# A change to a kernel

A Trainium2 kernel in raw Bass. Each change is traced through the code before it is run; then its result is given, and at the end why.

## The inputs

From the reference program:

~~~python
kernel_name = 'mk_audio_tower_d1_tok_audfeat768_r4_3a4d3a'
~~~

The reference program's inputs, by name, type and shape:

~~~text
x: float32 [8, 750, 192]
L0_tok_w_dw: float32 [192, 1, 7]
L0_tok_b_dw: float32 [192]
L0_tok_w_pw: float32 [192, 192, 1]
L0_tok_b_pw: float32 [192]
L0_tok_gamma: float32 [192]
L0_tok_beta: float32 [192]
L0_attn_w_qkv: float32 [192, 768]
L0_attn_temp: float32 [12, 1]
L0_attn_w_out: float32 [768, 192]
L0_attn_b_out: float32 [192]
L0_ffn_g1: float32 [192]
L0_ffn_b1: float32 [192]
L0_ffn_g2: float32 [192]
L0_ffn_b2: float32 [192]
L0_ffn_Wr: float32 [192]
L0_ffn_br: float32 []
L0_ffn_Wq: float32 [192, 192]
L0_ffn_bq: float32 [192]
L0_ffn_Wk: float32 [192, 192]
L0_ffn_bk: float32 [192]
L0_ffn_Wv: float32 [192, 192]
L0_ffn_bv: float32 [192]
L0_ffn_Wo: float32 [192, 192]
L0_ffn_bo: float32 [192]
L0_ffn_Wm: float32 [192, 192]
L0_ffn_bm: float32 [192]
L0_ffn_W1: float32 [192, 768]
L0_ffn_bf1: float32 [768]
L0_ffn_W2: float32 [768, 192]
L0_ffn_bf2: float32 [192]
~~~

## The kernel

This version passes the check below. Parts that the changes do not touch are left out, as marked.

~~~python
import concourse.bass as bass
from concourse import mybir
from contextlib import ExitStack
B, S, D, K = 8, 750, 192, 7
N = S // 2
P, T = 125, 3
C, CT = 96, 2
H1, IT = 12, 6
KF = N // 2 + 1
KL = D // 2 + 1
DV = D + 2
NE = N + 1
SEL = int(round(0.15 * N))
Q = 64
EPS = 1e-5
class Signal:
    def __init__(self, sem, per_batch):
        self.sem, self.per_batch = sem, per_batch
    def of(self, b, j=None):
        return self.sem, b * self.per_batch + (self.per_batch if j is None else j)
    def before(self, b, j=None):
        j = self.per_batch if j is None else j
        return self.sem, b * self.per_batch + (j - self.per_batch)
def audio_tower(nc, dram, out):
    fp32, bf16, fp32r = mybir.dt.float32, mybir.dt.bfloat16, mybir.dt.float32r
    ALU, ACT, AX = mybir.AluOpType, mybir.ActivationFunctionType, mybir.AxisListType
    with ExitStack() as ctx:
        def sb(name, shape, dt=fp32):
            return ctx.enter_context(nc.sbuf_tensor(name, shape, dt))
        def signal(name, per_batch=1):
            return Signal(ctx.enter_context(nc.semaphore(name)), per_batch)
# ... lines 32 to 38 left out
        w_qkv = sb("w_qkv_sb", [C, 2, CT, IT * 128], fp32r)
# ... lines 40 to 44 left out
        w_k = sb("w_k_sb", [C, 2, CT, D], fp32r)
        b_k = sb("b_k_sb", [C, CT])
        w_v = sb("w_v_sb", [C + 1, 2, CT, DV], fp32r)
        w_q = sb("w_q_sb", [C + 1, CT, D])
        w_o = sb("w_o_sb", [C + 1, CT, D])
        w_m = sb("w_m_sb", [C + 1, CT, D])
        w_mp = sb("w_mp", [C + 1, 2, CT, D], fp32r)
# ... lines 52 to 57 left out
        w_1 = sb("w_1_sb", [C, 2, CT, IT * 128], fp32r)
# ... lines 59 to 66 left out
        n2T = sb("n2T", [C, 2, CT, NE], fp32r)
# ... lines 68 to 70 left out
        scratch = sb("scratch", [128, 2, CT * NE])
        fc = scratch[0:C, 0].rearrange("c (t n) -> c t n", n=NE)
        fs = scratch[0:C, 1].rearrange("c (t n) -> c t n", n=NE)
        sines = even[:, :, 0:KL]
        xh = even
        xhT = sb("xhT", [C, 2, CT, NE], fp32r)
# ... lines 77 to 80 left out
        w_s = sb("w_s", [128, IT, NE])
        w_sq = sb("w_sq", [128, IT, NE])
# ... lines 83 to 85 left out
        lg = sb("lg", [128, NE])
        lgm = sb("lgm", [128, 4])
        pi = sb("pi", [128, NE])
        pi_high = sb("pi_high", [128, NE], fp32r)
        pi_parts = sb("pi_parts", [128, NE], fp32r)
        u = w_sq
        junk = sb("junk", [128, 2, NE])
# ... lines 93 to 98 left out
        nT = sb("nT", [C + 1, 2, CT, NE], fp32r)
        kT = sb("kT", [C, CT, NE])
        v = sb("v", [P, T, D])
        sexp = sb("sexp", [P, T])
        less = sb("less", [P, T, NE], bf16)
        putT = sb("putT", [Q, NE])
# ... lines 105 to 115 left out
        probs = sb("probs", [128, IT, NE])
        head_sel32 = probs[:, :, 0:128]
        w_k32 = kT[:].rearrange("c t n -> c (t n)")[:, 0:CT * D].rearrange("c (t d) -> c t d", d=D)
        w_v32 = v[0:C + 1].rearrange("c t n -> c (t n)")[:, 0:CT * (D + 1)].rearrange("c (t d) -> c t d", d=D + 1)
        probsT = sb("probsT", [P, IT, T, 128])
        spreader = sb("spreader", [128, IT, 32])
        cx0 = sb("cx0", [C, CT, Q])
        cx1 = sb("cx1", [C, CT, Q])
# ... lines 124 to 129 stand in the diff
        gelu = sb("gelu", [128, IT, NE])
        res_f = sb("res_f", [P, T, D])
        y_out = res_f
        xb = ctx.enter_context(nc.psum_tensor("xb", [128, 2, 512], fp32))
        yb = ctx.enter_context(nc.psum_tensor("yb", [128, 2, 512], fp32))
        zb = ctx.enter_context(nc.psum_tensor("zb", [128, 4, 512], fp32))
        taps_in = signal("taps_in", 16)
        first_in = signal("first_in", 16)
        x_ready = signal("x_ready", 16)
        dft_in = signal("dft_in", 16)
        norm_in = signal("norm_in", 16)
        qkv_in = signal("qkv_in", 16)
        head_in = signal("head_in", 16)
# ... lines 143 to 149 stand in the diff
        fa_ready, fcs_done = signal("fa_ready"), signal("fcs_done")
        y_ready, sines_done, spec_done = signal("y_ready", 2), signal("sines_done"), signal("spec_done")
        bn1, ag1, ve1, rs1 = signal("bn1"), signal("ag1"), signal("ve1"), signal("rs1")
        lnt_done, h0_done = signal("lnt_done", T), signal("h0_done", T)
        bn2, ag2, ve2, rs2 = signal("bn2"), signal("ag2"), signal("ve2"), signal("rs2")
        xh_done, xhT_ready, xhT_high, xhT_done = signal("xh_done", T), signal("xhT_ready"), signal("xhT_high", CT), signal("xhT_done", CT)
        qkv_ready, sq_done = signal("qkv_ready", IT), signal("sq_done", IT)
# ... lines 157 to 189 left out
        w1_ready, gelu_done = signal("w1_ready", IT), signal("gelu_done", IT)
        w2_ready, y_done, stored = signal("w2_ready", 2), signal("y_done", 2), signal("stored", 16)
# ... lines 192 to 196 left out
        def pieces(dst, name, cols=slice(None)):
            dst = dst if isinstance(dst, bass.AP) else dst[:]
            n = dst.shape[0]
            cut = n - n % 16
            src = dram[name]
            return [(dst[r0:r1, cols], src[r0:r1, cols]) for r0, r1 in ((0, cut), (cut, n)) if r1 > r0]
        firsts = pieces(w_pw, "w_pw") + pieces(dw[C:C + 1, 0, :], "ones_row")
        dfts = pieces(dft_n, "dft_n") + pieces(dft_d, "dft_d")
        norms = pieces(ident, "ident") + pieces(rows, "rows", slice(0, 2))
        qkvs = pieces(w_qkv32, "w_qkv")
        heads = (pieces(head_mask, "head_mask") + pieces(temp, "temp") + pieces(head_sel32, "head_sel") + pieces(low_rows, "low_rows")
                 + pieces(rows, "rows", slice(2, 8)))
        rests = [x for dst, name in (
# ... lines 210 to 219 stand in the diff
            step(2, 1, 0, 3)
            with eng.Fori(3, B - 1) as i:
                step(i, i - 1, i - 2, i + 1)
            step(B - 1, B - 2, B - 3, None)
            step(None, B - 1, B - 2, None)
            step(None, None, B - 1, None)
        def frames(t):
            return xb[0:P, t] if t < 2 else zb[0:P, 3]
        def score_bank(j):
# ... lines 229 to 234 stand in the diff
            sp.dma_start(x_in[:], dram["x"][0]).then_inc(x_ready.sem, 16)
            for dst, src in firsts:
                sp.dma_start(dst, src).then_inc(first_in.sem, 16)
            for dst, src in dfts:
                sp.dma_start(dst, src).then_inc(dft_in.sem, 16)
            for dst, src in norms:
                sp.dma_start(dst, src).then_inc(norm_in.sem, 16)
            for dst, src in qkvs:
                sp.dma_start(dst, src).then_inc(qkv_in.sem, 16)
            for dst, src in heads:
                sp.dma_start(dst, src).then_inc(head_in.sem, 16)
            def load(b):
                sp.wait_ge(*dw_done.before(b))
                sp.dma_start(x_in[:], dram["x"][b]).then_inc(x_ready.sem, 16)
# ... lines 249 to 255 stand in the diff
                if not first(b):
                    done, ring = (v if isinstance(v, int) else sp.snap(v) for v in (done, ring))
                    sp.wait_ge(stored.sem, ring)
                sp.wait_ge(y_done.sem, done)
                sp.wait_ge(first_in.sem, FIRST)
                sp.dma_start(out[b].rearrange("(t p) d -> p t d", p=P), y_out[:]).then_inc(stored.sem, 16)
            load(2)
            load(3)
            load(4)
            store(0)
            with sp.Fori(3, B - 2) as i:
# ... lines 267 to 275 stand in the diff
            dve.memset(ones_bf[:], 1.0).then_inc(consts.sem, 1)
            dve.memset(nr[:, :, D + 1:D + 2], 1.0).then_inc(consts.sem, 1)
            dve.memset(w_s[:, :, N:NE], 1.0).then_inc(consts.sem, 1)
            dve.wait_ge(taps_in.sem, 16)
            def stats(src, buffers, bn):
                for t in range(T):
                    ins = dve.bn_stats(buffers[0][:, t, :], src[:, t, :])
# ... lines 283 to 292 left out
            def depthwise(b, k0, k1):
                if b is None:
# ... lines 295 to 299 left out
                for k in range(k0, k1):
                    for c in range(CT):
                        src = x_in[:, c, k:k + S]
                        if k == 0:
                            ins = dve.tensor_scalar(dw[0:C, c, :], src, w_dw[:, c, 0:1], w_dw[:, c, K:K + 1], ALU.mult, ALU.add)
                        else:
                            dve.wait_ge(*dw_done.of(b, CT * (k - 1) + c + 1))
                            ins = dve.scalar_tensor_tensor(out=dw[0:C, c, :], in0=src, scalar=w_dw[:, c, k:k + 1],
                                                           in1=dw[0:C, c, :], op0=ALU.mult, op1=ALU.add)
                        ins.then_inc(dw_done.sem, 1)
            def depthwise_first():
                dve.wait_ge(*x_ready.of(0))
                for t in range(T):
# ... lines 313 to 315 left out
                    for k in range(K):
                        for c in range(CT):
                            src, dst = x_in[:, c, k + f0:k + f1], dw[0:C, c, f0:f1]
                            if k == 0:
                                ins = dve.tensor_scalar(dst, src, w_dw[:, c, 0:1], w_dw[:, c, K:K + 1], ALU.mult, ALU.add)
                            else:
                                dve.wait_ge(sem, base + CT * (k - 1) + c + 1)
# ... lines 323 to 328 stand in the diff
                for t in range(T):
                    dve.wait_ge(*relu_done.of(b, t + 1))
                    src = frames(t)
                    dve.scalar_tensor_tensor(out=pooled_h[:, t, :], in0=src[:, D:2 * D], scalar=0.0, in1=even[:, t, :],
                                             op0=ALU.max, op1=ALU.max).then_inc(pool_done.sem, 1)
            def spectrum_stats(b):
                if first(b):
# ... lines 336 to 342 left out
                dve.tensor_tensor(res[:, :, KL:D], cosines[:, :, KL - 2:0:-1], sines[:, :, KL - 2:0:-1], ALU.subtract)\
# ... lines 344 to 346 left out
            def spectrum_center(b):
                aggregate(b, ln1, bn1, ag1)
                plus_eps(ln1, ve1)
                for t in range(T):
                    dve.scalar_tensor_tensor(out=res[:, t, :], in0=res[:, t, :], scalar=ln1[1][:, t, 0:1], in1=rows[:, 0, :],
                                             op0=ALU.subtract, op1=ALU.mult).then_inc(lnt_done.sem, 1)
# ... lines 353 to 362 left out
            def second_norm(b):
# ... lines 364 to 366 left out
                for t in range(T):
                    dve.tensor_scalar(xh[:, t, :], res[:, t, :], ln2[1][:, t, 0:1], ln2[3][:, t:t + 1],
                                      ALU.subtract, ALU.mult).then_inc(xh_done.sem, 1)
            def front_input(b):
                for c in range(CT):
                    dve.wait_ge(*xhT_high.of(b, c + 1))
                    dve.tensor_tensor(xhT[:, 1, c, 0:N], xb[0:C, c, 0:N], xhT[:, 0, c, 0:N], ALU.subtract).then_inc(xhT_done.sem, 1)
# ... lines 374 to 384 left out
            def token_max(b):
                dve.wait_ge(*lg_ready.of(b))
                dve.tensor_reduce(lgm[:, 0:1], xb[:, 0, 0:N], AX.X, ALU.max, negate=True).then_inc(lmax_done.sem, 1)
            def token_softmax(b):
# ... lines 389 to 392 left out
                dve.tensor_scalar(pi[:, 0:N], lg[:, 0:N], lgm[:, 2:3], None, ALU.mult).then_inc(pi_steps.sem, 1)
                dve.wait_ge(*pi_steps.of(b, 2))
                dve.reciprocal(pi[:, N:NE], lgm[:, 3:4]).then_inc(pi_steps.sem, 1)
# ... lines 396 to 402 left out
            def token_products(b, j0, j1):
                for j in range(j0, j1):
                    dve.wait_ge(*pib_ready.of(b, j + 1))
                    dve.tensor_tensor(u[:, j, :], w_s[:, j, :], xb[:, j % 2, 0:NE], ALU.mult).then_inc(u_done.sem, 1)
# ... lines 407 to 410 left out
            def dots_of(b, j):
                dve.wait_ge(*u_done.of(b, j + 1))
                dve.tensor_tensor_reduce(out=junk[:, j % 2, 0:N], in0=u[:, j, 0:N], in1=w_s[:, j, 0:N], scale=1.0, scalar=0.0,
                                         op0=ALU.mult, op1=ALU.add, accum_out=dots[:, j:j + 1]).then_inc(dots_done.sem, 1)
            def scaled_weights(b):
                if first(b):
                    dve.wait_ge(rest_in.sem, REST)
                dve.wait_ge(*dots_done.of(b))
                dve.tensor_tensor(natt[:], dots[:], u[:, :, N], ALU.mult).then_inc(att_steps.sem, 1)
# ... lines 420 to 426 left out
            def third_norm(b):
                dve.wait_ge(*hb_done.of(b))
                for k, (t0, t1) in enumerate(((0, 2), (2, 3))):
                    dve.wait_ge(*o_ready.of(b, k + 1))
                    dve.tensor_tensor(res[:, t0:t1, :], xb[0:P, k, 0:D * (t1 - t0)].rearrange("p (t d) -> p t d", d=D),
                                      res[:, t0:t1, :], ALU.add).then_inc(h1_done.sem, 1)
# ... lines 433 to 440 left out
                for t in range(T):
                    dve.scalar_tensor_tensor(out=nr[:, t, 0:D], in0=res[:, t, :], scalar=ln3[1][:, t, 0:1], in1=rows[:, 3, :],
                                             op0=ALU.subtract, op1=ALU.mult).then_inc(nrt_done.sem, 1)
# ... lines 444 to 449 left out
            def block_input(b):
                if not first(b):
                    dve.wait_ge(*h2_done.before(b))
                for t in range(T):
                    dve.tensor_scalar(zed[:, t, :], res[:, t, :], ln3[1][:, t, 0:1], rs34[:, 0, t:t + 1],
                                      ALU.subtract, ALU.mult).then_inc(z_done.sem, 1)
            def pooled_row(b):
                dve.wait_ge(*pwm_high.of(b))
                dve.tensor_tensor(w_mp[C:C + 1, 1, 1, :], w_m[C:C + 1, 1, :], w_mp[C:C + 1, 0, 1, :], ALU.subtract)\
                   .then_inc(pwm_low.sem, 1)
            def routed_input(b):
                dve.wait_ge(*nT_high.of(b))
                dve.tensor_tensor(nT[0:C, 1, :, 0:N], zb[0:C, 0:2, 0:N], nT[0:C, 0, :, 0:N], ALU.subtract).then_inc(nT_done.sem, 1)
            def score_row(b):
                dve.wait_ge(*sc_row_high.of(b))
                dve.tensor_tensor(nT[C:C + 1, 1, 1, 0:N], zb[C:C + 1, 2, 0:N], nT[C:C + 1, 0, 1, 0:N], ALU.subtract)\
# ... lines 466 to 471 left out
            def ranks(b):
# ... lines 473 to 478 left out
                for t in range(T):
                    if t > 0:
                        dve.tensor_scalar(less[:, t, 0:P * t], zb[0:P, 2, 0:P * t], nr[:, t, D:D + 1], None, ALU.is_gt)
                    if t < T - 1:
                        dve.tensor_scalar(less[:, t, P * t + P:N], zb[0:P, 2, P * t + P:N], nr[:, t, D:D + 1], None, ALU.is_ge)
# ... lines 484 to 500 left out
            def slots(b):
# ... lines 502 to 504 left out
                dve.tensor_scalar(putT[:, 0:N], zb[0:Q, 3, 0:N], slot[:], None, ALU.is_equal).then_inc(putT_done.sem, 1)
# ... lines 506 to 513 left out
            def attention_max(b, j):
# ... lines 515 to 517 left out
                dve.tensor_reduce(nmax[:, j:j + 1], score_bank(j)[:, 0:N], AX.X, ALU.max, negate=True).then_inc(qmax_done.sem, 1)
# ... lines 519 to 537 left out
            def attention_out(b):
# ... lines 539 to 542 left out
                dve.tensor_tensor(att[:], zb[0:Q, 1, 0:D], msel[:], ALU.subtract).then_inc(att_done.sem, 1)
            def fifth_norm(b):
# ... lines 545 to 547 left out
                for k, (t0, t1) in enumerate(((0, 2), (2, 3))):
                    dve.wait_ge(*mix_ready.of(b, k + 1))
                    dve.tensor_tensor(h2[:, t0:t1, :], zb[0:P, 2 + k, 0:D * (t1 - t0)].rearrange("p (t d) -> p t d", d=D),
                                      zed[:, t0:t1, :], ALU.add).then_inc(h2_done.sem, 1)
# ... lines 552 to 557 left out
                for t in range(T):
                    dve.scalar_tensor_tensor(out=n2[:, t, :], in0=h2[:, t, :], scalar=ln5[1][:, t, 0:1], in1=rows[:, 5, :],
                                             op0=ALU.subtract, op1=ALU.mult).then_inc(n2t_done.sem, 1)
# ... lines 561 to 564 left out
                    dve.scalar_tensor_tensor(out=n2[:, t, :], in0=n2[:, t, :], scalar=ln5[3][:, t:t + 1], in1=rows[:, 6, :],
                                             op0=ALU.mult, op1=ALU.add).then_inc(n2_done.sem, 1)
            def forward_input(b):
                dve.wait_ge(*n2T_high.of(b))
                dve.tensor_tensor(n2T[:, 1, :, 0:N], zb[0:C, 0:2, 0:N], n2T[:, 0, :, 0:N], ALU.subtract).then_inc(n2T_done.sem, 1)
            def result(b, i):
                if i == 0:
# ... lines 572 to 584 stand in the diff
                depthwise(w, *taps[0])
                if middle:
                    scores(q)
                    ranks(q)
                if front:
                    spectrum_stats(p)
                if middle:
                    slots(q)
                    pooled_tokens(q)
                if front:
# ... lines 595 to 597 left out
                if front:
                    spectrum_norm(p)
                if middle:
                    score_row(q)
                if front:
                    second_norm(p)
                if middle:
# ... lines 605 to 610 stand in the diff
                    if middle:
                        attention_max(q, j)
                    if j in (1, 3, 5):
                        depthwise(w, *taps[1 + j // 2])
                if front:
                    token_norms(p)
                    if first(p):
                        dve.tensor_copy(head_sel[:], head_sel32).then_inc(consts.sem, 1)
                depthwise(w, *taps[4])
                if front:
# ... lines 621 to 623 left out
                if front:
# ... lines 625 to 628 left out
                if front:
                    token_products(p, 3, 5)
                if middle:
                    attention_out(q)
                if front:
                    token_products(p, 5, 6)
                    scaled_weights(p)
                if middle:
                    fifth_norm(q)
# ... lines 638 to 649 stand in the diff
            pipeline(dve, step)
# ... lines 651 to 670 stand in the diff
            def step(p, q, r, w):
                if p is not None:
                    power(p, ln1[3], ln1[2], ve1, rs1)
                if p is not None:
                    power(p, ln2[3], ln2[2], ve2, rs2)
                if p is not None:
                    if first(p):
# ... lines 678 to 690 stand in the diff
                    power(p, rs34, ve34, ve3, rs3)
                if q is not None:
                    pool.wait_ge(*h2_done.of(q))
                    pool.wait_ge(*hz_done.of(q))
                    if not first(q):
                        pool.wait_ge(*stored.before(q))
                    pool.tensor_tensor(res_f[:], res_q[:], h2[:], ALU.add).then_inc(h12_done.sem, 1)
                if p is not None:
# ... lines 699 to 702 left out
            pipeline(pool, step)
        @block.scalar
        def _(act):
            def relu(b):
                if not first(b):
                    act.wait_ge(*xhT_ready.before(b))
                for t in range(T):
# ... lines 710 to 715 stand in the diff
                    act.wait_ge(*o_ready.before(b))
                act.activation(fc[:, :, 0:KF], xb[0:C, :, 0:KF], ACT.Copy)
                act.activation(fs[:, :, 0:KF], xb[0:C, :, KF:2 * KF], ACT.Copy)
                act.activation(fc[:, :, KF:N], xb[0:C, :, KF - 1:0:-1], ACT.Copy)
                act.activation(fs[:, :, KF:N], xb[0:C, :, 2 * KF - 1:KF:-1], ACT.Copy, scale=-1.0).then_inc(fcs_done.sem, 1)
            def spectrum_sines(b):
                act.wait_ge(*y_ready.of(b, 1))
                act.activation(sines, xb[0:P, 1, 0:T * KL].rearrange("p (t l) -> p t l", l=KL), ACT.Copy).then_inc(sines_done.sem, 1)
# ... lines 724 to 730 stand in the diff
                    act.activation(xhT[:, 0, c, 0:N], xb[0:C, c, 0:N], ACT.Copy).then_inc(xhT_high.sem, 1)
                if first(b):
                    act.wait_ge(consts.sem, FILLS)
            def squares(b, j):
                act.wait_ge(*qkv_ready.of(b, j + 1))
                if j == 0 and not first(b):
                    act.wait_ge(*dots_done.before(b))
                    act.wait_ge(*o_ready.before(b))
                act.activation(w_s[:, j, 0:N], xb[:, j % 2, 0:N], ACT.Copy)
                act.activation(w_sq[:, j, 0:N], xb[:, j % 2, 0:N], ACT.Square, accum_out=nrm[:, j:j + 1]).then_inc(sq_done.sem, 1)
            def token_exp(b):
                act.wait_ge(*lmax_done.of(b))
                act.activation(lg[:, 0:N], xb[:, 0, 0:N], ACT.Exp, bias=lgm[:, 0:1], accum_out=lgm[:, 1:2]).then_inc(lexp_done.sem, 1)
            def scaled_weights(b):
                if first(b):
                    act.wait_ge(rest_in.sem, REST)
                act.wait_ge(*att_steps.of(b))
                for j in range(3):
                    ins = act.activation(w_oa[:, j, :], w_out[:, j, :], ACT.Copy, scale=natt[:, j:j + 1])
                ins.then_inc(woa_act_done.sem, 1)
            def routed_input(b):
                act.wait_ge(*nT_ready.of(b))
# ... lines 753 to 759 stand in the diff
                if not first(b):
                    act.wait_ge(*ql_ready.before(b))
                for c in range(CT):
                    ins = act.activation(kT[:, c, 0:N], zb[0:C, 2 + c, 0:N], ACT.Identity, bias=b_k[:, c:c + 1])
                ins.then_inc(kT_done.sem, 1)
                for k, (t0, t1) in enumerate(((0, 2), (2, 3))):
                    src = zb[0:P, k, 0:DV * (t1 - t0)].rearrange("p (t d) -> p t d", d=DV)
# ... lines 767 to 769 left out
                    act.activation(sexp[:, t0:t1], src[:, :, D], ACT.Exp, scale=-1.0).then_inc(sexp_done.sem, 1)
                for k, (t0, t1) in enumerate(((0, 2), (2, 3))):
                    src = zb[0:P, k, 0:DV * (t1 - t0)].rearrange("p (t d) -> p t d", d=DV)
                    act.activation(v[:, t0:t1, :], src[:, :, 0:D], ACT.Copy).then_inc(v_done.sem, 1)
            def score_row(b):
                act.wait_ge(*less_done.of(b))
                act.activation(nT[C:C + 1, 0, 1, 0:N], zb[C:C + 1, 2, 0:N], ACT.Copy).then_inc(sc_row_high.sem, 1)
            def pooled_row(b):
# ... lines 778 to 780 left out
                act.activation(w_m[C:C + 1, 1, :], zb[0:1, 1, 64:64 + D], ACT.Copy).then_inc(pwm_done.sem, 1)
                act.wait_ge(*pwm_done.of(b))
                act.activation(w_mp[C:C + 1, 0, 1, :], w_m[C:C + 1, 1, :], ACT.Copy).then_inc(pwm_high.sem, 1)
            def slots(b):
                act.wait_ge(*put_ready.of(b))
                act.activation(put[:], zb[0:P, 0, 0:T * Q].rearrange("p (t q) -> p t q", q=Q), ACT.Copy).then_inc(put_done.sem, 1)
            def selected(b):
                act.wait_ge(*ns_ready.of(b))
                act.activation(nsT[0:C, 0, :], zb[0:C, 3, 0:Q], ACT.Copy)
                act.activation(nsT[:, 1, :], zb[0:C + 1, 3, Q:2 * Q], ACT.Copy).then_inc(ns_done.sem, 1)
            def selected_mix(b):
                act.wait_ge(*ms_ready.of(b))
                if not first(b):
                    act.wait_ge(*att_done.before(b))
                act.activation(msel[:], zb[0:Q, 1, 0:D], ACT.Copy).then_inc(ms_done.sem, 1)
# ... lines 796 to 802 stand in the diff
                act.activation(probs[:, j, 0:N], score_bank(j)[:, 0:N], ACT.Exp, bias=nmax[:, j:j + 1],
                               accum_out=psum_p[:, j:j + 1]).then_inc(prob_done.sem, 1)
            def turned(b, j):
                act.wait_ge(*prT_ready.of(b, j + 1))
                act.activation(probsT[:, j, :, :], zb[0:P, 2 + j % 2, 0:T * 128].rearrange("p (t q) -> p t q", q=128),
                               ACT.Copy).then_inc(prT_done.sem, 1)
            def context(b):
                act.wait_ge(*pv_ready.of(b))
                if not first(b):
                    act.wait_ge(*cx1_done.before(b))
                even_rows = zb[0:C, 0, 0:4 * Q].rearrange("c (k a q) -> c k a q", k=CT, a=2)[:, :, 0, :]
                act.activation(cx0[:], even_rows, ACT.Copy, scale=parity[:, 0:1]).then_inc(cx0_done.sem, 1)
# ... lines 815 to 821 stand in the diff
            def gelus(b, j):
                act.wait_ge(*w1_ready.of(b, j + 1))
                if j == 0 and not first(b):
                    act.wait_ge(*w2_ready.before(b))
                act.activation(gelu[:, j, 0:N], yb[:, j % 2, 0:N], ACT.Gelu, bias=b_1[:, j:j + 1]).then_inc(gelu_done.sem, 1)
            def step(p, q, r, w):
# ... lines 828 to 833 stand in the diff
                    spectrum_parts(p)
                if middle:
                    keys_values(q)
                if last and middle:
# ... lines 838 to 843 stand in the diff
                    gelus(r, 0)
                    gelus(r, 1)
                    gelus(r, 2)
                if middle:
                    slots(q)
                if last:
                    gelus(r, 3)
# ... lines 851 to 853 left out
                if last:
# ... lines 855 to 858 left out
                if front:
                    front_input(p)
                if last and middle:
                    act.activation(table_hint[:], ones[0:1, 0:1], ACT.Exp)
                for j in range(IT):
                    if middle:
                        exponentials(q, j)
                    if front:
# ... lines 867 to 872 left out
                if front:
# ... lines 874 to 876 left out
                if front:
# ... lines 878 to 882 left out
        def _(pe):
            mm = pe.matmul
            def transposes(src, dst):
                for c in range(CT):
                    for t in range(T):
                        ins = pe.transpose(dst[0:C, c, tok(t)], src[:, t, chan(c)], ident[0:P, 0:P])
# ... lines 889 to 894 left out
            def pointwise(b, q):
# ... lines 896 to 898 left out
                for t in range(T):
# ... lines 900 to 904 left out
                    if t == 2 and q is not None and not first(q):
# ... lines 906 to 926 left out
                            ins = mm(xb[0:P, r, KL * t:KL * t + KL], f[:, c, tok(t)], dft_d[:, r, c, :], start=(c == 0), stop=(c == 1))
                    ins.then_inc(y_ready.sem, 1)
            def front_input(b):
                if first(b):
                    pe.wait_ge(norm_in.sem, NORM)
                pe.wait_ge(*xh_done.of(b))
                transposes(xh, xb).then_inc(xhT_ready.sem, 1)
# ... lines 934 to 940 stand in the diff
                    if j == 0:
                        pe.wait_ge(*xhT_done.of(b, c + 1))
                    ins = split_product(xb[:, j % 2, 0:NE], w_qkv[:, :, c, 128 * j:128 * j + 128], xhT[:, :, c, :], c == 0, c == 1)
                ins.then_inc(qkv_ready.sem, 1)
            def token_logits(b):
                pe.wait_ge(*rhead_done.of(b))
                for j in range(IT):
                    g = j % 4
                    ins = mm(xb[32 * g:32 * g + 32, 0, 0:N], rhead[:, j, :], w_sq[:, j, 0:N], start=(j < 4), stop=(j + 4 >= IT))
                ins.then_inc(lg_ready.sem, 1)
            def spread(b, j):
                if j == 0:
                    if first(b):
                        pe.wait_ge(consts.sem, SELECTORS)
# ... lines 955 to 957 left out
                mm(xb[:, j % 2, 0:NE], head_sel[:, j, :], pi_parts[:], start=True, stop=True).then_inc(pib_ready.sem, 1)
# ... lines 959 to 965 left out
                    if t:
                        ins.then_inc(o_ready.sem, 1)
            def routed_input(b):
                pe.wait_ge(*nr_done.of(b))
                if not first(b):
                    pe.wait_ge(*n2T_done.before(b))
# ... lines 972 to 978 stand in the diff
                if not first(b):
                    pe.wait_ge(*h2_done.before(b))
                for k in range(CT):
                    for c in range(CT):
                        ins = split_product(zb[0:C, 2 + k, 0:NE], w_k[:, :, c, chan(k)], nT[0:C, :, c, :], c == 0, c == 1)
                ins.then_inc(k_ready.sem, 1)
                for t in range(T):
                    o = zb[0:P, t // 2, DV * (t % 2):DV * (t % 2) + DV]
                    split_product(o, nT[:, :, 0, tok(t)], w_v[:, :, 0, :], True, False)
                    ins = split_product(o, nT[0:C, :, 1, tok(t)], w_v[0:C, :, 1, :], False, True)
# ... lines 989 to 1006 left out
            def pooled_row(b):
                pe.wait_ge(*pl_done.of(b))
                for c in range(CT):
                    ins = mm(zb[0:1, 1, 64:64 + D], pl[:, c:c + 1], w_m[0:C, c, :], start=(c == 0), stop=(c == 1))
                ins.then_inc(pwm_ready.sem, 1)
            def ranks(b):
                pe.wait_ge(*less_done.of(b))
                for t in range(T):
                    ins = mm(zb[0:Q, 3, 0:N], ones_bf[:], less[:, t, 0:N], start=(t == 0), stop=(t == T - 1))
# ... lines 1016 to 1028 left out
            def selected_products(b):
# ... lines 1030 to 1036 left out
                for c in range(CT):
                    ins = mm(zb[0:Q, 1, 0:D], nsT[:, c, :], w_m[:, c, :], start=(c == 0), stop=(c == 1))
                ins.then_inc(ms_ready.sem, 1)
            def logits(b, c, r):
# ... lines 1041 to 1045 left out
                if r is not None:
                    pe.wait_ge(*gelu_done.of(r, IT - 1 + c))
                for i in range(3):
                    rows32 = slice(32 * i, 32 * i + 32)
                    ins = mm(score_bank(3 * c + i)[:, 0:N], qb[rows32, c, :, :].rearrange("p h q -> p (h q)"), kT[rows32, c, 0:N],
# ... lines 1051 to 1080 left out
            def mixed(b, t):
                if t == 0:
                    pe.wait_ge(*pwm_low.of(b))
                for c in range(CT):
                    split_product(zb[0:P, 2 + t // 2, D * (t % 2):D * (t % 2) + D], nT[:, :, c, tok(t)], w_mp[:, :, c, :], c == 0, False)
# ... lines 1086 to 1088 left out
                ins = mm(zb[0:P, 2 + t // 2, D * (t % 2):D * (t % 2) + D], putT[:, tok(t)], att[:], start=False, stop=True)
                if t:
                    ins.then_inc(mix_ready.sem, 1)
            def forward_input(b):
                pe.wait_ge(*n2_done.of(b))
                transposes(n2, zb).then_inc(n2T_ready.sem, 1)
            def forward_up(b, j):
# ... lines 1096 to 1102 stand in the diff
                if j >= 2:
                    pe.wait_ge(*gelu_done.of(b, j - 1))
                for c in range(CT):
# ... lines 1106 to 1123 stand in the diff
                    forward_up(r, 0)
                if middle:
                    routed_input(q)
                if front:
                    over_tokens(p)
                if middle:
                    keys_values(q, p)
                if last:
                    forward_up(r, 1)
                if middle:
                    score_sums(q)
                if front:
# ... lines 1136 to 1139 left out
                if last:
                    forward_up(r, 2)
                    forward_up(r, 3)
# ... lines 1143 to 1145 left out
                if last:
                    forward_up(r, 4)
# ... lines 1148 to 1150 left out
                if last:
                    forward_up(r, 5)
                if middle:
                    selected_products(q)
                if front:
                    front_input(p)
                if middle:
                    logits(q, 0, r)
                for j in range(IT):
                    if front:
                        qkv(p, j)
                    if middle:
                        if j == 2:
# ... lines 1164 to 1170 stand in the diff
                    token_logits(p)
                if middle:
                    turn(q, IT - 1)
# ... lines 1174 to 1180 stand in the diff
                        spread(p, 2 * c)
                        spread(p, 2 * c + 1)
                if middle:
                    context(q)
                    mixed(q, 0)
                if front:
                    spread(p, 4)
                if middle:
                    mixed(q, 2)
# ... lines 1190 to 1196 stand in the diff
                    replaced(q, 0)
# ... lines 1198 to 1210 stand in the diff
    import concourse.bacc as bacc
    from concourse.bass_utils import run_bass_kernel_spmd as run
    f = np.float32
    a = {k: np.asarray(v) for k, v in inputs.items()}
    def tiles(w, p):
        return np.ascontiguousarray(w.reshape(-1, p, w.shape[-1]).transpose(1, 0, 2))
    def with_row(w, row):
        extra = np.stack([row, np.zeros_like(row)])[None]
        return np.concatenate([tiles(w, C), extra], 0)
    x = np.zeros((B, CT, C, S + 6), f)
    x[:, :, :, 3:3 + S] = a["x"].transpose(0, 2, 1).reshape(B, CT, C, S)
    n, k, d = np.arange(N), np.arange(KF), np.arange(D)
    turn_n = 2 * np.pi * ((n[:, None] * k) % N) / N
# ... lines 1224 to 1231 left out
    data = {
# ... lines 1233 to 1241 left out
        "w_qkv": tiles(a["L0_attn_w_qkv"], C),
# ... lines 1243 to 1247 left out
        "w_k": tiles(a["L0_ffn_Wk"], C),
        "b_k": a["L0_ffn_bk"].reshape(CT, C).T,
        "w_v": with_row(np.concatenate([a["L0_ffn_Wv"], a["L0_ffn_Wr"][:, None]], 1),
# ... lines 1251 to 1253 left out
        "w_m": with_row(a["L0_ffn_Wm"], a["L0_ffn_bm"]),
# ... lines 1255 to 1260 left out
        "w_1": tiles(a["L0_ffn_W1"], C),
# ... lines 1262 to 1267 left out
    for name, value in data.items():
# ... lines 1269 to 1271 left out
        dram[name] = nc.dram_tensor(f"in_{name}", value.shape, mybir.dt.float32, kind="ExternalInput").ap()
    out = nc.dram_tensor("out_0", (B, N, D), mybir.dt.float32, kind="ExternalOutput").ap()
    audio_tower(nc, dram, out)
    result = run(nc, [arrays], core_ids=[0])
    return result.results[0]["out_0"]
~~~

## The check

Each version is built for the chip and then run in the instruction-level simulator with its race detector on. The run must end, and the outputs must be finite and agree with the reference within bounds. A version can fail by a data race, a semaphore race, a deadlock, NaN or inf, wrong values, a read of memory that it has not written, or a refusal by the build. The simulator fills memory that was never written with NaN and refuses most reads of bytes that still belong to an earlier tile.

## Change 1, to the kernel above

~~~diff
--- before.py
+++ after.py
@@ -124,6 +124,7 @@
         cxT = sb("cxT", [C + 1, CT, Q])
         att = sb("att", [Q, D])
         w_qkv32 = probsT[0:C].rearrange("c j t q -> c (j t q)")[:, 0:CT * IT * 128].rearrange("c (t i) -> c t i", t=CT)
+        w_1_32 = w_qkv32
         n2 = sb("n2", [P, T, D])
         h2 = sb("h2", [P, T, D])
         table_hint = sb("table_hint", [1, 1])
@@ -143,7 +144,7 @@
         rest_in = signal("rest_in", 16)
         w_1_in = signal("w_1_in", 16)
         consts = signal("consts")
-        split = signal("split")
+        pads, highs, lows = signal("pads"), signal("highs"), signal("lows")
         dw_done = signal("dw_done", CT * (K))
         dw_part = signal("dw_part", CT * K * (T - 1))
         pw_ready, relu_done, pool_done = signal("pw_ready", T), signal("relu_done", T), signal("pool_done", T)
@@ -210,10 +211,12 @@
             (w_out, "w_out"), (w_k32, "w_k"), (w_v32, "w_v"), (w_m, "w_m"), (w_2, "w_2"), (w_q, "w_q"), (w_o, "w_o"),
             (b_k, "b_k"), (q_mask, "q_mask"), (parity, "parity"), (pair, "pair"), (fold, "fold"), (later, "later"), (slot, "slot"), (b_1, "b_1"),
             (nsT[C:C + 1, 0, :], "ones_q"), (cxT[C:C + 1, 0, :], "ones_q2")) for x in pieces(dst, name)]
-        MEMSETS, WEIGHTS = 5, 5
-        SPLIT = MEMSETS + 2 * WEIGHTS
+        PADS, WEIGHTS = 6, 5
         FILLS, SELECTORS = 5, 6
         FIRST, DFT, NORM, QKV, HEAD, REST = (16 * len(x) for x in (firsts, dfts, norms, qkvs, heads, rests))
+        def split_parts(k):
+            weight, parts = ((w_qkv32, w_qkv), (w_1_32, w_1), (w_k32, w_k), (w_v32, w_v), (w_m[:], w_mp))[k]
+            return weight, parts[:, 0, :, 0:weight.shape[-1]], parts[:, 1, :, 0:weight.shape[-1]]
         def pipeline(eng, step):
             step(0, None, None, 1)
             step(1, 0, None, 2)
@@ -229,6 +232,8 @@
             return (zb[:, 0], zb[:, 1], yb[:, 0], yb[:, 1], zb[:, 0], zb[:, 1])[j]
         def first(b):
             return isinstance(b, int) and b == 0
+        def ends(b):
+            return isinstance(b, int) and b == B - 1
         @block.sync
         def _(sp):
             sp.dma_start(w_dw[:], dram["w_dw"]).then_inc(taps_in.sem, 16)
@@ -249,7 +254,7 @@
             load(1)
             for dst, src in rests:
                 sp.dma_start(dst, src).then_inc(rest_in.sem, 16)
-            sp.wait_ge(split.sem, MEMSETS + 2)
+            sp.wait_ge(lows.sem, 1)
             sp.dma_start(w_qkv32, dram["w_1"]).then_inc(w_1_in.sem, 16)
             def store(b):
                 done, ring = y_done.of(b)[1], stored.before(b)[1]
@@ -267,9 +272,12 @@
                 load(i + 2)
                 store(i - 2)
             store(B - 4)
-            for b in range(B - 3, B):
+            for b in range(B - 3, B - 1):
                 store(b)
-            sp.wait_ge(*stored.of(B - 1))
+            for k, (t0, t1) in enumerate(((0, 2), (2, 3))):
+                sp.wait_ge(*y_done.of(B - 1, k + 1))
+                sp.dma_start(out[B - 1].rearrange("(t p) d -> p t d", p=P)[:, t0:t1], y_out[:, t0:t1, :]).then_inc(stored.sem, 16)
+            sp.wait_ge(stored.sem, 16 * B + 16)
         @block.vector
         def _(dve):
             dve.memset(ones[:], 1.0).then_inc(consts.sem, 1)
@@ -323,6 +331,10 @@
                                 ins = dve.scalar_tensor_tensor(out=dst, in0=src, scalar=w_dw[:, c, k:k + 1], in1=dst,
                                                                op0=ALU.mult, op1=ALU.add)
                             ins.then_inc(sem, 1)
+            def split_low(k):
+                weight, high, low = split_parts(k)
+                dve.wait_ge(highs.sem, 1 if k == 0 else WEIGHTS)
+                dve.tensor_tensor(low, weight, high, ALU.subtract).then_inc(lows.sem, 1)
             def pool_pairs(b):
                 if not first(b):
                     dve.wait_ge(*fa_ready.before(b))
@@ -572,13 +584,16 @@
                     dve.wait_ge(*h12_done.of(b))
                 t0, t1 = ((0, 2), (2, 3))[i]
                 dve.wait_ge(*w2_ready.of(b, i + 1))
-                dve.tensor_tensor(y_out[:, t0:t1, :], yb[0:P, i, 0:D * (t1 - t0)].rearrange("p (t d) -> p t d", d=D),
+                src = yb[0:P, i, 0:D * (t1 - t0)].rearrange("p (t d) -> p t d", d=D) if not ends(b) else zb[0:P, t0:t1, 0:D]
+                dve.tensor_tensor(y_out[:, t0:t1, :], src,
                                   res_f[:, t0:t1, :], ALU.add).then_inc(y_done.sem, 1)
             def step(p, q, r, w):
                 front, middle, last = p is not None, q is not None, r is not None
-                taps = ((0, 0), (0, 2), (2, 3), (3, 3), (3, 5), (5, 7)) if first(p) else ((0, 3), (3, 4), (4, 5), (5, 6), (6, 7), (7, 7))
+                taps = ((0, 4), (4, 5), (5, 6), (6, 7), (7, 7), (7, 7)) if first(p) else ((0, 3), (3, 4), (4, 5), (5, 6), (6, 7), (7, 7))
                 if front:
                     pool_pairs(p)
+                if first(p):
+                    split_low(0)
                 if middle:
                     block_input(q)
                     routed_input(q)
@@ -605,6 +620,9 @@
                     queries(q)
                 if front:
                     front_input(p)
+                if first(p):
+                    for k in range(1, WEIGHTS):
+                        split_low(k)
                 if middle:
                     pooled_row(q)
                 for j in range(IT):
@@ -638,12 +656,15 @@
                     fifth_norm_end(q)
                 if last:
                     result(r, 0)
+                if last and (front or not middle):
                     result(r, 1)
                 depthwise(w, *taps[5])
                 if front:
                     third_norm(p)
                 if middle:
                     forward_input(q)
+                if last and middle and not front:
+                    result(r, 1)
                 if front:
                     third_norm_end(p)
             depthwise_first()
@@ -651,20 +672,14 @@
         @block.gpsimd
         def _(pool):
             pool.memset(half3[:], -0.5).then_inc(consts.sem, 1)
-            pool.memset(xhT[:].bitcast(fp32), 0.0).then_inc(split.sem, 1)
-            pool.memset(n2T[:].bitcast(fp32), 0.0).then_inc(split.sem, 1)
-            pool.memset(nT[:].bitcast(fp32), 0.0).then_inc(split.sem, 1)
-            pool.memset(w_v[:].bitcast(fp32), 0.0).then_inc(split.sem, 1)
-            pool.wait_ge(split.sem, 4)
-            pool.memset(nT[C:C + 1, 0, 0, :].bitcast(fp32), 1.0).then_inc(split.sem, 1)
-            def split_weight(k, parts, weight):
-                high, low = (parts[:, i, ..., 0:weight.shape[-1]] if len(weight.shape) == 3 else parts[:, i] for i in range(2))
-                pool.tensor_copy(high, weight).then_inc(split.sem, 1)
-                pool.wait_ge(split.sem, MEMSETS + 2 * k + 1)
-                pool.tensor_tensor(low, weight, high, ALU.subtract).then_inc(split.sem, 1)
-            pool.wait_ge(consts.sem, FILLS)
-            pool.wait_ge(qkv_in.sem, QKV)
-            split_weight(0, w_qkv, w_qkv32)
+            for tokens in (xhT, n2T, nT):
+                pool.memset(tokens[:, :, :, N:NE].bitcast(fp32), 0.0).then_inc(pads.sem, 1)
+            pool.memset(w_v[:, :, :, D + 1:DV].bitcast(fp32), 0.0).then_inc(pads.sem, 1)
+            pool.wait_ge(pads.sem, 4)
+            pool.memset(nT[C:C + 1, 0, 0, 0:N].bitcast(fp32), 1.0).then_inc(pads.sem, 1)
+            pool.wait_ge(pads.sem, 5)
+            pool.memset(nT[C:C + 1, 1, 0, 0:N].bitcast(fp32), 0.0).then_inc(pads.sem, 1)
+            pool.wait_ge(pads.sem, PADS)
             def power(b, out_, in_, ve, rs):
                 pool.wait_ge(*ve.of(b))
                 pool.tensor_tensor(out_[:], in_[:], half3[:] if len(in_.shape) == 3 else half3[:, 0, :], ALU.pow).then_inc(rs.sem, 1)
@@ -678,13 +693,6 @@
                         pool.wait_ge(head_in.sem, HEAD)
                     pool.wait_ge(*xh_done.of(p))
                     pool.tensor_tensor(res[:], res[:], rows[:, 2:3, :].to_broadcast([P, T, D]), ALU.add).then_inc(hb_done.sem, 1)
-                if first(p):
-                    pool.wait_ge(rest_in.sem, REST)
-                    pool.wait_ge(w_1_in.sem, 16)
-                    split_weight(1, w_1, w_qkv32)
-                    split_weight(2, w_k, w_k32)
-                    split_weight(3, w_v, w_v32)
-                    split_weight(4, w_mp, w_m[:])
                 if q is not None:
                     power(q, ln5[3], ln5[2], ve5, rs5)
                 if p is not None:
@@ -710,6 +718,9 @@
                     act.wait_ge(*pw_ready.of(b, t + 1))
                     src = frames(t)
                     act.activation(even[:, t, :], src[:, 0:D], ACT.Relu).then_inc(relu_done.sem, 1)
+            def split_high(k):
+                weight, high, _ = split_parts(k)
+                act.activation(high, weight, ACT.Copy).then_inc(highs.sem, 1)
             def spectrum_parts(b):
                 act.wait_ge(*fa_ready.of(b))
                 if not first(b):
@@ -724,7 +735,7 @@
             def front_input(b):
                 act.wait_ge(*xhT_ready.of(b))
                 if first(b):
-                    act.wait_ge(split.sem, MEMSETS)
+                    act.wait_ge(pads.sem, PADS)
                 else:
                     act.wait_ge(*qkv_ready.before(b))
                 for c in range(CT):
@@ -753,7 +764,8 @@
                 if not first(b):
                     act.wait_ge(*mix_ready.before(b))
                 else:
-                    act.wait_ge(split.sem, SPLIT)
+                    act.wait_ge(pads.sem, PADS)
+                    act.wait_ge(lows.sem, WEIGHTS)
                 act.activation(nT[0:C, 0, :, 0:N], zb[0:C, 0:2, 0:N], ACT.Copy).then_inc(nT_high.sem, 1)
             def keys_values(b):
                 act.wait_ge(*k_ready.of(b))
@@ -796,7 +808,8 @@
             def exponentials(b, j):
                 act.wait_ge(*qmax_done.of(b, j + 1))
                 if j == 0 and first(b):
-                    act.wait_ge(split.sem, SPLIT)
+                    act.wait_ge(pads.sem, PADS)
+                    act.wait_ge(lows.sem, WEIGHTS)
                 elif j == 0:
                     act.wait_ge(*prT_ready.before(b))
                     act.wait_ge(*rsum_done.before(b))
@@ -815,7 +828,7 @@
             def forward_input(b):
                 act.wait_ge(*n2T_ready.of(b))
                 if first(b):
-                    act.wait_ge(split.sem, MEMSETS)
+                    act.wait_ge(pads.sem, PADS)
                 else:
                     act.wait_ge(*w1_ready.before(b))
                 act.activation(n2T[:, 0, :, 0:N], zb[0:C, 0:2, 0:N], ACT.Copy).then_inc(n2T_high.sem, 1)
@@ -828,6 +841,9 @@
                 front, middle, last = p is not None, q is not None, r is not None
                 if front:
                     relu(p)
+                if first(p):
+                    act.wait_ge(qkv_in.sem, QKV)
+                    split_high(0)
                 if middle:
                     routed_input(q)
                 if front:
@@ -838,6 +854,12 @@
                     act.activation(table_hint[:], ones[0:1, 0:1], ACT.Gelu)
                 if front:
                     spectrum_sines(p)
+                if first(p):
+                    act.wait_ge(rest_in.sem, REST)
+                    for k in range(2, WEIGHTS):
+                        split_high(k)
+                    act.wait_ge(w_1_in.sem, 16)
+                    split_high(1)
                 if middle:
                     score_row(q)
                 if last:
@@ -934,7 +956,8 @@
             def qkv(b, j):
                 if j == 0:
                     if first(b):
-                        pe.wait_ge(split.sem, MEMSETS + 2)
+                        pe.wait_ge(pads.sem, PADS)
+                        pe.wait_ge(lows.sem, 1)
                 if j >= 2:
                     pe.wait_ge(*sq_done.of(b, j - 1))
                 for c in range(CT):
@@ -972,7 +995,8 @@
                 transposes(nr, zb).then_inc(nT_ready.sem, 1)
             def keys_values(b, p):
                 if first(b):
-                    pe.wait_ge(split.sem, SPLIT)
+                    pe.wait_ge(pads.sem, PADS)
+                    pe.wait_ge(lows.sem, WEIGHTS)
                 pe.wait_ge(*nT_done.of(b))
                 if p is not None:
                     pe.wait_ge(*pool_done.of(p))
@@ -1096,7 +1120,7 @@
                 if j == 0:
                     pe.wait_ge(*n2T_done.of(b))
                     if first(b):
-                        pe.wait_ge(split.sem, SPLIT)
+                        pe.wait_ge(lows.sem, WEIGHTS)
                         pe.wait_ge(*prob_done.of(b))
                     else:
                         pe.wait_ge(*y_done.before(b))
@@ -1106,18 +1130,28 @@
                     ins = split_product(yb[:, j % 2, 0:NE], w_1[:, :, c, 128 * j:128 * j + 128], n2T[:, :, c, :], c == 0, c == 1)
                 ins.then_inc(w1_ready.sem, 1)
             def forward_down(b, t, j, q=None):
-                if t + j == 0:
-                    if q is not None:
+                if t == 0:
+                    if j == 0 and q is not None:
                         pe.wait_ge(*prob_done.of(q))
-                    pe.wait_ge(*gelu_done.of(b))
-                    if first(b):
+                    if j == 0 and first(b):
                         pe.wait_ge(rest_in.sem, REST)
-                o = yb[0:P, t // 2, D * (t % 2):D * (t % 2) + D]
+                    pe.wait_ge(*gelu_done.of(b, j + 1))
+                o = zb[0:P, t, 0:D] if ends(b) else yb[0:P, t // 2, D * (t % 2):D * (t % 2) + D]
                 ins = mm(o, gelu[:, j, tok(t)], w_2[:, j, :], start=(j == 0), stop=(j == IT - 1))
                 if t and j == IT - 1:
                     ins.then_inc(w2_ready.sem, 1)
+            def last_forward(b):
+                for j in range(IT + 2):
+                    if j < IT:
+                        forward_up(b, j)
+                    if j >= 2:
+                        for t in range(T):
+                            forward_down(b, t, j - 2)
             def step(p, q, r, w):
                 front, middle, last = p is not None, q is not None, r is not None
+                if not middle and not front:
+                    last_forward(r)
+                    return
                 if front:
                     pointwise(p, q)
                 if last:
@@ -1164,7 +1198,7 @@
                             logits(q, 1, r)
                         if j:
                             turn(q, j - 1)
-                if last:
+                if last and front:
                     for j in range(IT):
                         forward_down(r, 0, j, q)
                 if front:
@@ -1174,7 +1208,7 @@
                 for c in range(CT):
                     if middle:
                         values(q, c)
-                    if last:
+                    if last and front:
                         for j in range(3 * c, 3 * c + 3):
                             forward_down(r, 1, j)
                     if front:
@@ -1190,7 +1224,7 @@
                     attention_out(q)
                 if front:
                     spread(p, 5)
-                if last:
+                if last and front:
                     forward_down(r, 2, 0)
                     forward_down(r, 2, 1)
                 if middle:
@@ -1198,13 +1232,20 @@
                     mixed(q, 1)
                     replaced(q, 1)
                     replaced(q, 2)
-                if last:
+                if last and front:
                     for j in range(2, IT):
                         forward_down(r, 2, j)
                 if front:
                     token_out(p)
+                if last and not front:
+                    for t in range(2):
+                        for j in range(IT):
+                            forward_down(r, t, j, q)
                 if middle:
                     forward_input(q)
+                if last and not front:
+                    for j in range(IT):
+                        forward_down(r, 2, j)
             pipeline(pe, step)
 def kernel(**inputs):
     import numpy as np
~~~

### Trace

1. Hunks in order.
- `w_1_32` becomes a second name for `w_qkv32`, which lies in probsT.
- `split` is replaced by `pads`, `highs` and `lows`. PADS is 6, and `split_parts(k)` picks buffers.
- `ends(b)` is new.
- SP waits `lows >= 1` before loading w_1. The last store becomes two DMAs with a final wait of 16*B+16.
- DVE gains `split_low`, the first-step taps change, and `result` reads zb banks 0 to 2 for b=7. `result(6,1)` moves behind `forward_input(7)`.
- Pool loses its full memsets, its weight splits and the waits on consts, qkv_in, rest_in and w_1_in. It gains pad memsets.
- ACT gains `split_high` in order 0, 2, 3, 4, 1.
- PE waits are renamed, `forward_down` waits per j and targets zb for b=7, `last_forward` is new, and the drain step is reordered.

2. Coverage of the narrowed memsets. Is any byte now read unwritten? Column N of xhT, n2T and nT is zeroed, and columns 0:N come from `front_input`, `forward_input` and `routed_input`. w_v has DV=194: column 193 is memset, and columns 0:193 come from w_v32, whose width is D+1. In nT row C, c=0 gets 1.0 in the high part and 0.0 in the low part. `keys_values` reads row C only at c=0; its c=1 product uses `nT[0:C, :, 1, ...]`. `mixed` reads row C at c=1, which `score_row` writes on ACT and DVE; part of its wait list is left out. In the high part at c=0, column N of row C was 1.0 and is now 0, but row C at c=0 is read only through `tok(t)`, inside 0:375. The bytes are covered.

3. pads count: three token pads, w_v, the ones row and the zero row make 6 = PADS. The waits at 4, 5 and 6 are met by Pool alone.

4. Removed `consts >= FILLS` on Pool: does `power` still see half3? The half3 memset precedes the pad memsets on the same queue. The Trainium skill page on PSUM calls the GpSimd queue strict FIFO, but the GPSIMD page warns that another core's share may lag. Waiting for a later Pool instruction's semaphore joins all eight cores, and each core has then finished its earlier half3 share. `pool.wait_ge(pads.sem, PADS)` therefore covers half3 before `power`. ACT keeps its own FILLS wait in `front_input`.

5. High and low parts. `split_high(0)` follows `qkv_in`; `split_low(0)` waits highs 1. Splits 2, 3 and 4 follow `rest_in`, and 1 follows `w_1_in`. Because the order is 0, 2, 3, 4, 1, would a wait by k+1 be wrong? The line waits for `WEIGHTS` = 5 for every k >= 1, so all highs are present. Only ACT increments highs and only DVE increments lows.

6. Overwriting of the staging areas. The w_1 DMA into probsT waits lows 1, which follows both the ACT read and the DVE read of w_qkv32. kT, v, w_m row C and probsT are rewritten by ACT in batch 0's middle part, and ACT `routed_input(0)` waits `lows >= 5` first. PE reads w_qkv after lows 1 and the others after lows 5. Shapes: w_qkv32 is [96,2,768], matching `w_qkv[:, 0, :, 0:768]`; w_m is [97,2,192], matching w_mp. ACT Copy into fp32r and DVE subtract with an fp32r input are both forms `front_input` has. Both SBUF inputs of the subtract start at partition 0.

7. Is there a cycle in step 0? ACT runs relu(0), split 0, spectrum parts and sines, splits 2 to 4, then waits w_1_in. SP reaches that DMA after load(1), which needs dw_done 14 from `depthwise_first`, then the rests, then lows 1. DVE runs pool_pairs(0) after relu, then `split_low(0)`; it needs only highs 1. DVE next runs depthwise(1,0,4), needing x_ready of 1, which SP issued before waiting on lows. `split_low(1..4)` stands after DVE `front_input(0)`, whose xhT_high comes from ACT after split 1. No edge returns.

8. Taps in step 0: 0-4, 4-5, 5-6, 6-7, then empty. That is seven taps once, 14 increments. dw is overwritten after pool_pairs(0) has waited for relu_done of all t, so pointwise(0) has finished. Lines 295-299 are left out.

9. The weaker gelu wait. `forward_down(r,0,0)` writes yb bank 0 after `gelu_done(r,1)` only; could gelu 4 still be reading that bank? With q present, `prob_done(q)` in full is waited, and ACT issues the exponentials after all gelus of r. PE `logits` also waited gelu_done 5 and 6. The read is over. Both `last and front` steps and the drain step pass q.

10. Drain step (None,7,6). PE runs replaced(7), down(6,0) and down(6,1), then `forward_input(7)`, then down(6,2). PE waits n2_done(7), which DVE gives in `fifth_norm_end` before `result(6,0)`. `result(6,0)` waits w2_ready 13, raised by t=1, j=5. DVE reads yb bank 0 while PE writes yb bank 1, so no bank is shared. `result(6,1)` comes after DVE `forward_input(7)` and waits w2_ready 14. Pool's h12 for 7 waits stored 112, hence store(6) and y_done 14. Nothing in forward_input(7) needs that h12, since power of ln5 precedes it. No deadlock appears.

11. Final step, b=7. `forward_up(7,0)` waits n2T_done(7) and y_done 14. Trip j=2: up(2) waits gelu_done 43 and writes yb bank 0; down(t,0) waits gelu_done 43 and writes zb banks 0, 1, 2. Are those banks free? Banks 0 and 1 held the n2 transposes, read by ACT and DVE before n2T_done. Bank 2 held the mix, read before n2_done. Trip j=7 runs down(t,5), waiting gelu_done 48. Each t has its own bank, so the interleaved starts clear no other sum, as the PSUM page warns for a shared bank. ACT `gelus(7,0)` waits w2_ready 14, already issued.

12. Result and store of 7. `result(7,0)` waits w2_ready 15 and reads banks 0:2 while PE may write bank 2 only. `result(7,1)` waits 16. The source shape [125,2,192] equals that of res_f. The first DMA reads frames 0:2 and DVE writes frame 2, which is disjoint.

13. Stored total: 7*16 + 32 = 144 = 16*B+16. The ring wait for 112 vanished from SP; can the new DMA help meet Pool's wait for 112? The DMA follows y_done(7,1), which follows h12_done(7), which follows that wait. The two last DMAs share a semaphore, but the only wait over them is for their full sum.

14. Weighing. The riskiest new access is the PE write of batch 7's sums into zb banks 0 to 2 beside other work; `pe.wait_ge(*n2T_done.of(b))` closes it. The next is half3 without the FILLS wait, closed by the PADS wait. What remains open is in left-out lines. The forecast is that the version passes.

Verdict before the run: it passes the check (chance of passing: 84 in 100).

### Result

The version passed the check. It also gave the right result on a Trainium2 chip.

## Why change 1 passed

A near version failed with a data race:

~~~text
RaceCondition: Serialization hazard (Pool instruction with Q7 core 6 writing SBUF partitions 96-111 then Pool instruction with Q7 core 0 writing SBUF partitions 96-111): the earlier instruction is Pool instruction #9 and engine Pool is only synchronized with Pool instructions through #4 when the current instruction issues; two Q7 cores both reading, or both writing, the same 16 SBUF partitions at the same time can corrupt data and hang the Pool engine (seen on trn2 hardware). Make the Pool engine wait for the earlier instruction's completion before it issues the current one.
Earlier instruction:
[cut]
~~~

From that version to this one:

~~~diff
--- before.py
+++ after.py
@@ -676,6 +676,9 @@
                 pool.memset(tokens[:, :, :, N:NE].bitcast(fp32), 0.0).then_inc(pads.sem, 1)
             pool.memset(w_v[:, :, :, D + 1:DV].bitcast(fp32), 0.0).then_inc(pads.sem, 1)
+            pool.wait_ge(pads.sem, 4)
             pool.memset(nT[C:C + 1, 0, 0, 0:N].bitcast(fp32), 1.0).then_inc(pads.sem, 1)
+            pool.wait_ge(pads.sem, 5)
             pool.memset(nT[C:C + 1, 1, 0, 0:N].bitcast(fp32), 0.0).then_inc(pads.sem, 1)
+            pool.wait_ge(pads.sem, PADS)
             def power(b, out_, in_, ve, rs):
                 pool.wait_ge(*ve.of(b))
~~~

The easiest place to break is Pool's new row of memsets. The cores are counted from each operand's start partition.

The memsets over `nT` and `w_v` start at partition 0 and cover 97 partitions, so core 6 writes partition 96. `pool.memset(nT[C:C + 1, 0, 0, 0:N]...)` starts at 96, so core 0 writes it. Disjoint columns do not help.

`pool.wait_ge(pads.sem, 4)` completes all four pad memsets before that row write. The near version lacked it, and its message names core 6, then core 0, both on partitions 96-111. The earlier instruction is likely the `w_v` or `nT` pad memset, since the message cuts off before naming it.

Both row memsets use core 0, so the wait for 5 is not what separates cores 6 and 0. `pool.wait_ge(pads.sem, PADS)` separates the last row write from `power`, whose operands reach core 6's share. Dropping only either of these waits was not run.

The kernel before the change had `pool.wait_ge(split.sem, 4)` before its row memset.

The trace in hindsight. The forecast was right. Step 3 recounts correctly: three token pads, `w_v` and two row writes make 6. It treats the waits at 4, 5 and 6 only as counts to be met, and never asks which cores touch partition 96. Step 4 comes nearest, joining the cores through the PADS wait, but only for `half3`. The near version's hazard therefore went unexamined, and step 14 ranked the zb banks as the main risk instead. The figures 14, 43, 48, 112 and 144 recount correctly. Steps 2 and 8 rested partly on left-out lines. The pass settles those doubts for the simulated run, and the chip run also gave right values.

To carry over. When Pool memsets are narrowed or reordered, work out the Q7 cores from each operand's start partition. Where different cores both read, or both write, one group of 16 partitions, check that Pool waits for the earlier instruction to complete, even if the columns are disjoint.
